# A change to a kernel

A Trainium2 kernel in Tile. Each change is traced through the code before it is run; then its result is given, and at the end why.

## The inputs

From the reference program:

~~~python
kernel_name = 'mk_perceiver_d2_seqx_r4_699a8a'
~~~

The reference program's inputs, by name, type and shape:

~~~text
x: float32 [16, 64, 256]
ctx_1024: float32 [16, 1024, 256]
fside_BxS2_0: float32 [16, 1024]
mask_BxS2_bf0: bool [16, 1024]
mask_BxS2_bk0: bool [16, 1024]
L0_xattn_Wq: float32 [256, 256]
L0_xattn_bq: float32 [256]
L0_xattn_Wkv: float32 [256, 512]
L0_xattn_bkv: float32 [512]
L0_xattn_Wout: float32 [256, 256]
L0_xattn_bout: float32 [256]
L0_attn_Wq: float32 [256, 256]
L0_attn_bq: float32 [256]
L0_attn_Wk: float32 [256, 256]
L0_attn_bk: float32 [256]
L0_attn_Wv: float32 [256, 256]
L0_attn_bv: float32 [256]
L0_ffn_w_router: float32 [256, 8]
L0_ffn_w1: float32 [8, 256, 1024]
L0_ffn_w2: float32 [8, 1024, 256]
L0_ffn_bias: float32 [1, 1, 256]
L1_xattn_Wq_w: float32 [256, 256]
L1_xattn_Wq_b: float32 [256]
L1_xattn_Wkv_w: float32 [512, 256]
L1_xattn_Wkv_b: float32 [512]
L1_xattn_out_w: float32 [256, 256]
L1_xattn_out_b: float32 [256]
L1_attn_w_qkv: float32 [256, 768]
L1_attn_w_proj: float32 [256, 256]
L1_attn_b_proj: float32 [256]
L1_ffn_w_gate: float32 [704, 256]
L1_ffn_w_up: float32 [704, 256]
L1_ffn_w_down: float32 [256, 704]
~~~

## The kernel

This version passes the check below. Parts that the changes do not touch are left out, as marked.

~~~python
from contextlib import ExitStack, contextmanager, nullcontext
import numpy as np
import concourse.bass as bass
import concourse.tile as tile
from concourse import mybir
from concourse._compat import with_exitstack
F32 = mybir.dt.float32
I32 = mybir.dt.int32
U32 = mybir.dt.uint32
U8 = mybir.dt.uint8
AF = mybir.ActivationFunctionType
ALU = mybir.AluOpType
AX = mybir.AxisListType
PSUM = bass.MemoryType.PSUM
DRAM = bass.MemoryType.DRAM
P = 128
B, SQ, SK, D = 16, 64, 1024, 256
H, HD = 16, 16
T = B * SQ
NT = T // P
KC = D // P
E, CAP, FF = 8, 256, 1024
AHEAD = 9
NI = 704
BLK = 16
EPS = 1e-5
BIG = 1e30
_CONSTS = {}
# ... lines 29 to 50 left out
NFIRST = _CONSTS["tri"][0]
NCONST = _CONSTS["iota"][0]
COLB = ("L0_xattn_bq", "L0_xattn_bk", "L0_xattn_bv", "L0_attn_bq", "L0_attn_bk", "L1_xattn_bq", "L1_xattn_bk", "L1_xattn_bv")
ROWB = ("L0_xattn_bout", "L0_attn_bv", "L0_ffn_bias", "L1_xattn_out_b", "L1_attn_b_proj")
def _constants():
    c = np.zeros((P, _n), np.float32)
    def put(name, value):
        a, b = _CONSTS[name]
        c[:, a:b] = value
# ... lines 60 to 98 left out
def kernel_body(ctx: ExitStack, tc: tile.TileContext, a: dict, out: bass.AP):
    nc = tc.nc
    cpool = ctx.enter_context(tc.tile_pool(name="cpool", bufs=1))
    xpool = ctx.enter_context(tc.tile_pool(name="xpool", bufs=1))
    small = ctx.enter_context(tc.tile_pool(name="small", bufs=3))
    dram = ctx.enter_context(tc.tile_pool(name="dram", bufs=1, space=DRAM))
    psum = {}
    @contextmanager
    def banks(own, lent=0):
        with ExitStack() as st:
            psum["w"] = st.enter_context(tc.tile_pool(name="ps_w", bufs=8 - own - lent, space=PSUM))
            if own:
                psum["o"] = st.enter_context(tc.tile_pool(name="ps_o", bufs=own, space=PSUM))
            yield
    def bank():
        return psum["w"].tile([P, 512], F32, name="psw")
    consts = cpool.tile([P, NCONST], F32, name="consts")
    nc.gpsimd.dma_start(consts[:, :NFIRST], a["consts"][:, :NFIRST])
    def const(name):
        lo, hi = _CONSTS[name]
        return consts[:, lo:hi] if lo < NCONST else consts2[:, lo - NCONST : hi - NCONST]
    ident = const("ident")
    eps = const("eps")
    xf = a["x"].rearrange("b s d -> (b s) d")
    of = out.rearrange("b s d -> (b s) d")
    x = [xpool.tile([P, D], F32, name=f"x_{n}") for n in range(NT)]
    colb = cpool.tile([P, KC * len(COLB)], F32, name="colb")
    def colbias(name, dt):
        j = KC * COLB.index(name) + dt
        return colb[:, j : j + 1]
    first_layer, self_weights, cross_weights = ExitStack(), ExitStack(), ExitStack()
    mid = first_layer.enter_context(tc.tile_pool(name="mid", bufs=1))
    ahead = first_layer.enter_context(tc.tile_pool(name="ahead", bufs=2))
    spool = self_weights.enter_context(tc.tile_pool(name="spool", bufs=1))
    wpool = cross_weights.enter_context(tc.tile_pool(name="wpool", bufs=1))
    consts2 = mid.tile([P, _n - NCONST], F32, name="consts2")
    NB0 = 3
    rowb = [
        mid.tile([P, D * NB0], F32, name="rowb0"),
        cpool.tile([P, D * (len(ROWB) - NB0)], F32, name="rowb1"),
    ]
    def rowbias(name):
        j = ROWB.index(name)
        k = j - NB0 if j >= NB0 else j
        return rowb[j >= NB0][:, D * k : D * (k + 1)]
    def weight(name, cols, eng, pool=cpool):
        w = pool.tile([P, KC, cols], F32, name=f"w_{name}")
        eng.dma_start(w, a[name].rearrange("(c p) n -> p c n", p=P))
        return w
    w0kv = wpool.tile([P, KC, 2 * D], F32, name="w_L0_xattn_Wkv")
    w0kv_in = a["L0_xattn_Wkv"].rearrange("(c p) n -> p c n", p=P)
# ... lines 150 to 154 left out
    soon, later = [], []
    for n in range(1, NT):
        soon.append((x[n], xf[n * P : (n + 1) * P, :]))
    w0o = wpool.tile([P, KC, D], F32, name="w_L0_xattn_Wout")
    soon.append((w0o, a["L0_xattn_Wout"].rearrange("(c p) n -> p c n", p=P)))
    soon.append((rowb[0], a["rowb"][: D * NB0].partition_broadcast(P)))
    soon.append((rowb[1], a["rowb"][D * NB0 :].partition_broadcast(P)))
    soon.append((consts[:, NFIRST:], a["consts"][:, NFIRST:NCONST]))
    soon.append((consts2, a["consts"][:, NCONST:]))
    def later_weight(name, cols, pool=cpool):
        w = pool.tile([P, KC, cols], F32, name=f"w_{name}")
        later.append((w, a[name].rearrange("(c p) n -> p c n", p=P)))
        return w
    wa = [later_weight(f"L0_attn_{s}", D, spool) for s in ("Wq", "Wk", "Wv")]
    wr = later_weight("L0_ffn_w_router", E, mid)
# ... lines 170 to 175 left out
    def evacuate(dst, src, vector=None):
        turn[0] += 1
        if turn[0] % 2 if vector is None else vector:
            nc.vector.tensor_copy(dst, src)
        else:
            nc.scalar.copy(dst, src)
    def layernorm(pool):
        mv = small.tile([P, NT, 2], F32, name="mv")
        for n in range(NT):
            st = small.tile([P, 6], F32, name="bnst")
            nc.vector.bn_stats(st, x[n])
            nc.vector.bn_aggr(mv[:, n, :], st)
        sd = small.tile([P, NT], F32, name="sd")
        nc.scalar.activation(sd, mv[:, :, 1], AF.Sqrt, bias=eps)
        rstd = small.tile([P, NT], F32, name="rstd")
        nc.vector.reciprocal(rstd, sd)
        xn = pool.tile([P, NT, D], F32, name="xn")
        for n in range(NT):
            nc.vector.tensor_scalar(
                xn[:, n, :], x[n], mv[:, n, 0:1], rstd[:, n : n + 1], ALU.subtract, ALU.mult
            )
        return xn
    made = {}
    def bare(n):
        for _ in range(n):
            yield
    def layernorm_rows(pool, n, name="xnr", vector=False):
        st = small.tile([P, 6], F32, name="bnst")
        nc.vector.bn_stats(st, x[n])
        mv = small.tile([P, 2], F32, name="mvr")
        nc.vector.bn_aggr(mv, st)
        va = small.tile([P, 1], F32, name="var")
        nc.vector.tensor_scalar(va, mv[:, 1:2], EPS, None, ALU.add)
        half = small.tile([P, 1], I32, name="half")
        nc.vector.tensor_scalar(half, va.bitcast(I32), 1, None, ALU.logical_shift_right)
        r = small.tile([P, 1], F32, name="rsd")
        nc.vector.tensor_scalar(r.bitcast(I32), half, -1.0, 1597463007.0, ALU.mult, ALU.add)
        t = small.tile([P, 1], F32, name="nwt")
        xn = pool.tile([P, D], F32, name=name)
        if vector:
            nc.vector.tensor_scalar(va, va, -0.5, None, ALU.mult)
            for _ in range(3):
                nc.vector.tensor_scalar(t, r, va, r, ALU.mult, ALU.mult)
                nc.vector.scalar_tensor_tensor(r, t, 1.5, r, ALU.add, ALU.mult)
            made[name] = nc.vector.tensor_scalar(xn, x[n], mv[:, 0:1], r, ALU.subtract, ALU.mult)
            return xn
        for _ in range(3):
            nc.gpsimd.tensor_scalar(t, r, va, r, ALU.mult, ALU.mult)
            nc.gpsimd.tensor_scalar(t, t, -0.5, 1.5, ALU.mult, ALU.add)
            nc.gpsimd.tensor_tensor(r, r, t, ALU.mult)
        made[name] = nc.gpsimd.tensor_scalar(xn, x[n], mv[:, 0:1], r, ALU.subtract, ALU.mult)
        yield
        yield
        yield
        return xn
    def transposed_rows(pool, xn, name="xTr"):
        pt = bank()
        for c in range(KC):
            nc.tensor.transpose(pt[:, c * P : (c + 1) * P], xn[:, c * P : (c + 1) * P], ident)
        xT = pool.tile([P, KC, P], F32, name=name)
        nc.scalar.copy(xT, pt[:, : 2 * P].rearrange("p (c t) -> p c t", c=KC))
        return xT
    def transposed(pool, xn, name, regroup=False):
        xT = pool.tile([P, KC, T], F32, name=name)
        for n in range(0, NT, 2):
            pt = bank()
            for c in range(KC):
                for j in range(2):
                    nc.tensor.transpose(
                        pt[:, (2 * c + j) * P : (2 * c + j + 1) * P],
                        xn[:, n + j, c * P : (c + 1) * P],
                        ident,
                    )
            if regroup:
                for c in range(KC):
# ... lines 251 to 253 left out
                    )
            else:
                evacuate(xT[:, :, n * P : (n + 2) * P], pt.rearrange("p (c t) -> p c t", c=KC))
        return xT
    def project_rows(n, oT, w, bias=None):
        pm = bank()
        for c in range(KC):
            nc.tensor.matmul(pm[:, :D], oT[:, c, :], w[:, c, :], start=(c == 0), stop=(c == KC - 1))
        if bias is None:
            nc.vector.tensor_tensor(x[n], pm[:, :D], x[n], ALU.add)
            return
        t = small.tile([P, D], F32, name="prow")
        nc.vector.tensor_tensor(t, pm[:, :D], bias, ALU.add)
        nc.gpsimd.tensor_tensor(x[n], x[n], t, ALU.add)
    def cross_attention(layer, wq, wkv, wo, bq, bk, bv, bo, mask, keep, bias, after, ready, arrive, idle):
        side = "right" if layer else "left"
        with ExitStack() as st:
            outer = st.enter_context(tc.tile_pool(name=f"xa0_{layer}", bufs=2, side=side, reuse_waits="tile"))
            two = st.enter_context(tc.tile_pool(name=f"xa2_{layer}", bufs=2, side=side, reuse_waits="tile"))
            ctxT, negb, kT, v, qm = {}, {}, {}, {}, {}
            NP = H // 2
            NK = SK // P
            single = st.enter_context(tc.tile_pool(name=f"xa1_{layer}", bufs=1, side=side, reuse_waits="tile"))
            bqm = single.tile([P, 2, KC], F32, name="bqm")
# ... lines 278 to 282 left out
            def load_context(b):
                if b < B and b not in ready and b not in ctxT:
                    ctxT[b] = two.tile([P, KC, SK], F32, name="ctxT")
                    nc.sync.dma_start(ctxT[b], a["ctxT"][b].rearrange("(c p) k -> p c k", p=P))
            def load_mask(b):
                m8 = outer.tile([P, SK], U8, name="m8")
                nc.sync.dma_start(m8, a[mask][b].partition_broadcast(P))
                nb = outer.tile([P, SK], F32, name="negb")
                if keep:
                    nc.gpsimd.tensor_scalar(nb, m8, -BIG, BIG, ALU.mult, ALU.add)
                else:
                    nc.gpsimd.tensor_scalar(nb, m8, BIG, 0.0, ALU.mult, ALU.add)
                if bias is not None:
                    for h in range(2):
                        cols = slice(h * 512, (h + 1) * 512)
                        ab = outer.tile([P, 512], F32, name="ab")
# ... lines 299 to 301 left out
            def load_keys(b):
                if b in ready:
                    kT[b] = outer.tile([P, KC, SK], F32, name="kT")
                    nc.sync.dma_start(kT[b], ready[b][0])
                    load_context(b + 1)
                    v[b] = outer.tile([P, NK, D], F32, name="v")
                    nc.sync.dma_start(v[b], ready[b][1])
                else:
                    load_context(b)
            def load(b):
                load_mask(b)
                load_keys(b)
            def project(b, step, vector=None):
                if step == 0:
                    kT[b] = outer.tile([P, KC, SK], F32, name="kT")
                    v[b] = outer.tile([P, NK, D], F32, name="v")
# ... lines 318 to 357 left out
            HK = SK // 2
            def sum_context(b):
                t = xsum[b] = ahead.tile([P, KC, SK], F32, name="actx").rearrange("p c (o k) -> p (c o) k", o=2)
                X = ctxT[b]
                for o, p0, p1 in (
                    (0, X[:, 0, HK:], X[:, 0, :HK]),
                    (1, X[:, 1, HK:], t[:, 0, :]),
                    (2, X[:, 1, HK:], X[:, 0, HK:]),
                    (3, t[:, 1, :], X[:, 1, :HK]),
                ):
                    nc.gpsimd.tensor_tensor(t[:, o, :], p0, p1, ALU.subtract)
            def project_seven(b, m, phase, part):
                X, t = ctxT[b], xsum[b]
                W = wkv.rearrange("p c (m d n) -> p c m d n", m=2, d=2)[:, :, m, :, :]
                def product(a_, x_):
                    pm = bank()
                    if m == 0:
                        nc.tensor.matmul(pm, a_, x_, start=True, stop=True)
                    else:
                        for q in range(4):
                            cols = slice(q * P, (q + 1) * P)
                            nc.tensor.matmul(pm[:, cols], x_[:, cols], a_, start=True, stop=True)
                    return pm
                def block(i, j):
                    if m == 0:
                        return kT[b][:, i, j * HK : (j + 1) * HK]
                    return v[b][:, 4 * j : 4 * j + 4, i * P : (i + 1) * P]
                def view(ap):
                    return ap if m == 0 else ap.rearrange("p (k d) -> p k d", k=4)
                def put(i, j, pm, other):
                    if m == 0:
                        nc.vector.scalar_tensor_tensor(
                            block(i, j), pm, colbias(bk, i), other, ALU.add, ALU.add
                        )
                    else:
                        nc.vector.tensor_tensor(block(i, j), view(pm), view(other), ALU.add)
                def put_far(i, j, pm, other):
                    stage = wdT.rearrange("p c n -> p (c n)")[:, i * HK : (i + 1) * HK]
                    if m == 0:
                        nc.scalar.activation(stage, pm, AF.Identity, bias=colbias(bk, i))
                    else:
                        nc.scalar.copy(stage, pm)
                    nc.gpsimd.tensor_tensor(block(i, j), view(stage), view(other), ALU.add)
                if (phase, part) == (0, 0):
                    if m == 0:
                        kT[b] = outer.tile([P, KC, SK], F32, name="kT")
                        v[b] = outer.tile([P, NK, D], F32, name="v")
                    s1[b, m] = ahead.tile([P, HK], F32, name="astage")
# ... lines 406 to 411 left out
                elif (phase, part) == (1, 0):
                    s5 = held[b, m] = ahead.tile([P, HK], F32, name="astage")
# ... lines 414 to 421 left out
            def queries(n):
                arrive(n, two, 1)
                xn = yield from layernorm_rows(single, n, "xnq", layer == 1 or n == 0)
                if layer:
                    nc.gpsimd.tensor_tensor(x[n], x[n], rowbias(bo), ALU.add)
                    yield from bare(6 if n else 0)
                xT = transposed_rows(single, xn, "xTq")
                yield from bare(3 if layer else 2)
                pm = bank()
                for dt in range(KC):
                    for c in range(KC):
                        nc.tensor.matmul(
                            pm[:, dt * P : (dt + 1) * P],
                            wq[:, c, dt * P : (dt + 1) * P],
                            xT[:, c, :],
                            start=(c == 0),
                            stop=(c == KC - 1),
                        )
                qm[n] = two.tile([P, KC, 2, 2, SQ], F32, name="qm")
                for dt in range(KC):
                    for j in range(2):
                        nc.scalar.activation(
                            qm[n][:, dt, :, j, :],
                            pm[:, dt * P : (dt + 1) * P].rearrange("p (b q) -> p b q", q=SQ),
                            AF.Identity,
                            scale=const("parq")[:, j : j + 1],
                            bias=bqm[:, j, dt : dt + 1],
                        )
            wide = st.enter_context(tc.tile_pool(name=f"xa3_{layer}", bufs=8, side=side, reuse_waits="tile"))
            turned = st.enter_context(tc.tile_pool(name=f"xa4_{layer}", bufs=8, side=side, reuse_waits="tile"))
            slots = [(b, dt, hf) for b in range(B) for dt in range(KC) for hf in range(2)]
            mn, sums, es, eT, po, osb = {}, {}, {}, {}, {}, {}
            NG = 4
            def scores(b, dt, hf):
                if dt == 0 and hf == 0:
                    mn[b] = two.tile([P, 2, NP], F32, name="mn")
                    sums[b] = two.tile([P, NP], F32, name="sums")
                if hf == 0:
                    for g in range(NG):
                        es[b, dt, g] = wide.tile([P, SK], F32, name="e")
                cols = slice(hf * 512, (hf + 1) * 512)
                sc = [bank() for _ in range(NG)]
                for g in range(NG):
                    r = 32 * g
                    nc.tensor.matmul(
# ... lines 467 to 469 left out
                        start=True,
                        stop=True,
                    )
                for g in range(NG):
                    pr = dt * NG + g
                    e = es[b, dt, g]
                    nc.vector.tensor_tensor_reduce(
# ... lines 477 to 479 left out
                        scale=1.0,
                        scalar=3e38 if hf == 0 else mn[b][:, 0, pr : pr + 1],
                        op0=ALU.add,
                        op1=ALU.min,
# ... lines 484 to 489 left out
            def transpose_keys(b, dt, k, vector):
                pt = bank()
                for g in range(NG):
                    nc.tensor.transpose(
                        pt[:, g * P : (g + 1) * P], es[b, dt, g][:, k * P : (k + 1) * P], ident
                    )
                eT[b, dt, k] = turned.tile([P, NG, P], F32, name="eT")
                evacuate(eT[b, dt, k], pt.rearrange("p (g q) -> p g q", g=NG), vector)
            def attend(b, dt, k):
                if dt == 0 and k == 0:
                    po[b] = psum["o"].tile([P, KC, P], F32, name="pso")
                e = eT.pop((b, dt, k))
                for g in range(NG):
                    pr = dt * NG + g
# ... lines 504 to 510 left out
            def outputs(b):
                n, half = b // 2, b % 2
                ot = two.tile([P, KC, P], F32, name="ot")
                evacuate(ot, po.pop(b), False)
                yield
                yield
                rec = two.tile([P, NP], F32, name="rec")
                nc.vector.reciprocal(rec, sums[b])
                if half == 0:
                    osb[n] = two.tile([P, NP, 2, HD], F32, name="osb")
                pq = bank()
                for c in range(KC):
                    nc.tensor.transpose(pq[:, c * P : (c + 1) * P], ot[:, c, :], ident)
                pov = pq[:, :D].rearrange("p (r j d) -> p r j d", j=2, d=HD)
                for j in range(2):
                    nc.vector.tensor_tensor(
                        osb[n][half * SQ : (half + 1) * SQ, :, j, :],
                        pov[j * SQ : (j + 1) * SQ, :, j, :],
                        rec[j * SQ : (j + 1) * SQ, :].unsqueeze(2).to_broadcast([SQ, NP, HD]),
                        ALU.mult,
                    )
                if half == 0:
                    return
                yield from bare(3 if layer else 2)
                pt = bank()
                rows = osb[n].rearrange("p r j d -> p (r j d)")
                for c in range(KC):
                    nc.tensor.transpose(pt[:, c * P : (c + 1) * P], rows[:, c * P : (c + 1) * P], ident)
                oT = two.tile([P, KC, P], F32, name="oT")
                for c in range(KC):
                    nc.vector.tensor_scalar(
                        oT[:, c, :], pt[:, c * P : (c + 1) * P], colbias(bv, c), None, ALU.add
                    )
                yield
                yield
                project_rows(n, oT, wo, None if layer else rowbias(bo))
            due = {}
            for b in range(1, B):
                if seven and b >= 2:
                    for m in range(2):
                        for phase in range(2):
                            due.setdefault(4 * b - 5 + 2 * m + phase, []).append((b, m, phase))
                elif b not in ready:
                    alone = b - 1 in ready and (b + 1 in ready or b + 1 == B)
                    for step in range(NP):
                        at = 4 * b - 6 + step if alone else 4 * b - 4 + step // 2
                        due.setdefault(max(0, at), []).append((b, step))
            chains = []
            def advance():
                for o in list(chains):
                    if next(o, o) is o:
                        chains.remove(o)
            def end(b):
                yield from outputs(b)
                if b % 2 == 1:
                    yield
                    yield from after(b // 2, two)
            if layer:
                for b in range(2):
                    with tc.high_priority(offset=700), tc.issue_after(made["yb", 1].ins):
                        load_mask(b)
                    with tc.high_priority(offset=700), tc.issue_after(made["yb", 3 + b].ins):
                        load_keys(b)
            else:
                load_keys(0)
                load_mask(0)
            with tc.manual_schedule(engines={mybir.EngineType.PE}):
                arrive(0, two, 0)
                chains.append(queries(0))
                if 0 not in ready:
                    project(0, 0)
                    advance()
                    project(0, 1)
                while chains:
                    advance()
                if not layer:
                    for w, source in soon[:2]:
                        nc.sync.dma_start(w, source)
# ... lines 589 to 592 left out
                scores(*slots[1])
                if 0 not in ready:
                    for step in range(2, NP):
                        project(0, step)
                for i in range(len(slots) + 1):
                    vector = i % 2 == 1
                    if i + 2 < len(slots):
                        scores(*slots[i + 2])
                    steps = due.pop(i, [])
                    for part in range(2):
                        for step in [s for s in steps if len(s) == 2][part::2]:
# ... lines 604 to 606 left out
                        if i < len(slots):
                            b, dt, hf = slots[i]
                            for k in (4 * hf + 2 * part, 4 * hf + 2 * part + 1):
                                transpose_keys(b, dt, k, vector and part == 0)
                                advance()
                    if i > 0:
                        b, dt, hf = slots[i - 1]
                        for k in range(4 * hf, 4 * hf + 4):
                            attend(b, dt, k)
                        if dt == KC - 1 and hf == 1:
                            chains.append(end(b))
                            next(chains[-1])
                    if i % 4 == 0 and i // 4 + 2 < B:
                        load(i // 4 + 2)
                        if seven:
                            sum_context(i // 4 + 2)
                        if i == 4:
                            for w, source in later:
                                nc.sync.dma_start(w, source)
                            later.clear()
                    if not layer and i == 4 * (B - 1) - 1:
                        for first in load_first:
                            load_ahead(first)
                    if i % 8 == 0 and i // 8 + 1 < NT:
                        arrive(i // 8 + 1, two, 0)
                    if i % 8 == 2 and i // 8 + 1 < NT:
                        chains.append(queries(i // 8 + 1))
                        next(chains[-1])
                while chains:
                    advance()
                    advance()
                    idle(1)
    def finish_rows(n, oT):
        pt = bank()
        for c in range(KC):
            nc.tensor.transpose(pt[:, c * P : (c + 1) * P], oT[:, c, n * P : (n + 1) * P], ident)
        nc.vector.tensor_tensor(x[n], pt[:, :D], x[n], ALU.add)
    def make_ahead(b):
        kd = dram.tile([P, KC, SK], F32, name=f"kd{b}")
        vd = dram.tile([P, SK // P, D], F32, name=f"vd{b}")
        ready[b] = (kd, vd)
        for step in range(8):
            pm = bank()
            s = ahead.tile([P, 512], F32, name="astage")
            if step < 4:
# ... lines 652 to 661 left out
                nc.sync.dma_start(kd[:, dt, cols], s)
            else:
                k = 2 * (step - 4)
                for j in range(2):
# ... lines 666 to 679 left out
    def load_ahead(b, put=nc.sync.dma_start):
        if b < AHEAD:
            actx[b] = ahead.tile([P, KC, SK], F32, name="actx")
            put(actx[b], a["ctxT"][b].rearrange("(c p) k -> p c k", p=P))
    for b in range(2):
        load_first.append(b)
    ahead_steps = (None for b in range(AHEAD) for _ in make_ahead(b))
    def fill(n):
        for _ in range(n):
            next(ahead_steps, None)
    def rotated(pool, xT, w, b, dt, cols, rot, cos, sin, L):
        pm = bank()
# ... lines 692 to 695 left out
        y = pool.tile([P, 512], F32, name="y")
        if b is None:
            nc.scalar.copy(y, pm)
        else:
            nc.scalar.activation(y, pm, AF.Identity, bias=colbias(b, dt))
        fill(1)
        pr = bank()
        nc.tensor.matmul(pr, rot, y, start=True, stop=True)
        shape = [P, 512 // L, L]
        yc = pool.tile([P, 512], F32, name="yc")
# ... lines 706 to 711 left out
        ys = pool.tile([P, 512], F32, name="ys")
# ... lines 713 to 717 left out
        )
        return yc, ys
    def column_attention(wq, wk, wv, bq, bk, bv, rot, cos, sin):
        with ExitStack() as st:
            one = st.enter_context(tc.tile_pool(name="ca1", bufs=1))
            with tc.tile_pool(name="ca0", bufs=1) as first:
                xn = layernorm(first)
                fill(1)
                xT = transposed(one, xn, "xT", True)
            two = st.enter_context(tc.tile_pool(name="ca2", bufs=2, reuse_waits="tile"))
            kz = one.tile([P, KC, SQ, 2, B], F32, name="kz")
            qT = one.tile([P, KC, T], F32, name="qT")
            vz = one.tile([P, SQ // 4, H // 2, 2, HD], F32, name="vz")
            oT = one.tile([P, KC, T], F32, name="oT")
            bz = one.tile([P, H // 2, 2, HD], F32, name="bz")
# ... lines 733 to 742 left out
            x2 = one.tile([P, KC, SQ, 2, B], F32, name="x2")
# ... lines 744 to 750 left out
            NG = 4
            NQ = 8
            def project(dt, hf):
                cols = slice(hf * 512, (hf + 1) * 512)
                yc, ys = rotated(two, xT, wk, bk, dt, cols, rot, cos, sin, B)
                nc.vector.tensor_tensor(yc, yc, ys, ALU.add)
                y3 = yc.rearrange("p (s l) -> p s l", l=B)
                seqs = slice(hf * 32, (hf + 1) * 32)
                nc.gpsimd.tensor_scalar(kz[:, dt, seqs, 0, :], y3, const("parq")[:, 0:1], 1.0, ALU.mult, ALU.mult)
                nc.scalar.activation(kz[:, dt, seqs, 1, :], y3, AF.Copy, scale=const("parq")[:, 1:2])
                yc, ys = rotated(two, xT, wq, bq, dt, cols, rot, cos, sin, B)
                nc.vector.tensor_tensor(qT[:, dt, cols], yc, ys, ALU.add)
# ... lines 763 to 785 left out
            def weights(hf):
                sc = [bank() for _ in range(NG)]
                for dt in range(KC):
                    for u in range(NQ):
                        for c in range(4):
                            for g in range(NG):
# ... lines 792 to 794 left out
                                nc.tensor.matmul(
                                    sc[g][32 * c : 32 * c + 32, o : o + B],
                                    kz[r, dt, s, :, :].rearrange("p j k -> p (j k)"),
                                    qT[r, dt, s * B : (s + 1) * B],
                                    start=True,
                                    stop=True,
                                )
                        if u % 4 == 3 and (dt, u) != (KC - 1, NQ - 1):
                            fill(1)
                W = NG * 256
                NB = W // B
                e = two.tile([P, W], F32, name="e")
                for g in range(NG):
                    nc.vector.transpose(e[:, g * 256 : (g + 1) * 256], sc[g][:, :256])
                e3 = e.rearrange("p (n k) -> p n k", k=B)
                wide = [P, NB, B]
                nc.vector.tensor_tensor(e3, e3, const("maskc").unsqueeze(1).to_broadcast(wide), ALU.add)
                mn = two.tile([P, NB], F32, name="mn")
                nc.vector.tensor_reduce(mn, e3, AX.X, ALU.min)
                nc.vector.tensor_tensor(e3, e3, mn.unsqueeze(2).to_broadcast(wide), ALU.subtract)
                nc.scalar.activation(e, e, AF.Exp, scale=-1.0)
                sums = two.tile([P, NB], F32, name="sums")
                nc.vector.tensor_reduce(sums, e3, AX.X, ALU.add)
                nc.vector.tensor_scalar(sums, sums, 1.0, None, ALU.add)
                nc.vector.reciprocal(sums, sums)
                nc.vector.tensor_tensor(e3, e3, sums.unsqueeze(2).to_broadcast(wide), ALU.mult)
                eT = two.tile([P, NG, KC, NQ, B], F32, name="eT")
                nc.vector.transpose(eT.rearrange("p g c u q -> p (g c u q)"), e)
                return eT
            def attend(hf, eT):
                po = [bank() for _ in range(4)]
                for dt in range(KC):
                    for u in range(NQ):
                        for g in range(NG):
                            for c in range(4):
                                r = slice(32 * c, 32 * c + 32)
                                o = (dt * NQ + u) * B
                                nc.tensor.matmul(
                                    po[c][32 * g : 32 * g + 32, o : o + B],
                                    vz[r, hf * NQ + u, dt * NG + g, :, :].rearrange("p j d -> p (j d)"),
                                    eT[r, g, dt, u, :],
                                    start=True,
                                    stop=True,
                                )
                        if u % 4 == 3 and (dt, u) != (KC - 1, NQ - 1):
                            fill(1)
                for c in range(4):
# ... lines 842 to 861 left out
            fill(2)
            for n in range(NT):
                finish_rows(n, oT)
    def fp4_tiles(pool, tag, most):
        return (
            pool.tile([P, most], F32, name=f"t{tag}"),
            pool.tile([P, most], F32, name=f"m{tag}"),
            pool.tile([P, most // BLK], F32, name=f"scl{tag}"),
            pool.tile([P, most // BLK], F32, name=f"rsc{tag}"),
        )
    def fp4(tiles, dst, src, rows, n, lo=0):
        nb = n // BLK
        shape = [rows, nb, BLK]
        t, m, scl, rsc = (
            tile_[:rows, lo // d : lo // d + n // d] for tile_, d in zip(tiles, (1, 1, BLK, BLK))
        )
        t3 = t.rearrange("p (g k) -> p g k", k=BLK)
        s3 = src.rearrange("p (g k) -> p g k", k=BLK)
        nc.vector.tensor_reduce(scl, s3, AX.X, ALU.max, apply_absolute_value=True)
        nc.vector.tensor_scalar(scl, scl, 1.0 / 6.0, 1e-12, ALU.mult, ALU.max)
        nc.vector.reciprocal(rsc, scl)
        nc.vector.tensor_scalar(rsc, rsc, 1.0 - 2.0**-23, None, ALU.mult)
        nc.vector.tensor_tensor(
            t3, s3, rsc.unsqueeze(2).to_broadcast(shape), ALU.mult
        )
        yield
        nc.vector.tensor_scalar(m.bitcast(I32), t.bitcast(I32), 0x7F800000, None, ALU.bitwise_and)
        nc.vector.tensor_scalar(m, m, 1.0, 1.5 * 2.0**22, ALU.max, ALU.mult)
        nc.vector.tensor_tensor(t, t, m, ALU.add)
        yield
        nc.vector.tensor_tensor(t, t, m, ALU.subtract)
        nc.vector.tensor_tensor(
            dst.rearrange("p (g k) -> p g k", k=BLK), t3, scl.unsqueeze(2).to_broadcast(shape), ALU.mult
        )
        yield
    def moe(between):
        with ExitStack() as st:
            one = st.enter_context(tc.tile_pool(name="moe1", bufs=1))
            two = st.enter_context(tc.tile_pool(name="moe2", bufs=2))
            four = st.enter_context(tc.tile_pool(name="moe4", bufs=4))
            rows0 = ExitStack()
            first = rows0.enter_context(tc.tile_pool(name="moe0", bufs=1))
            xn = layernorm(first)
            xd = dram.tile([T, D], F32, name="xd")
            nc.sync.dma_start(xd.rearrange("(n p) d -> p n d", p=P), xn)
            fill(4)
            xT = transposed(first, xn, "xT")
            fill(1)
            S3 = [P, NT, E]
            lg = bank()[:, : NT * E]
            for n in range(NT):
                for c in range(KC):
                    nc.tensor.matmul(
# ... lines 915 to 920 left out
            def tiny(name, shape=(P, NT), dtype=F32):
                return one.tile(list(shape), dtype, name=name)
            def wide8(t):
                return t.unsqueeze(2).to_broadcast(S3)
            vec = nc.vector
            fill(3)
# ... lines 927 to 938 left out
            for k in range(2):
# ... lines 940 to 948 left out
                if k == 0:
                    vec.scalar_tensor_tensor(sc, oh, -4.0, sc, ALU.mult, ALU.add)
                idx.append(ix)
                hot.append(oh)
            both = tiny("rt_both", S3)
            vec.tensor_tensor(both, hot[0], hot[1], ALU.add)
            bf = both.rearrange("p n e -> p (n e)")
            cnt = bank()
            nc.tensor.matmul(cnt[:, :64], const("tri"), bf, start=True, stop=True)
            nc.tensor.matmul(cnt[:, 64:128], const("ones"), bf, start=True, stop=True)
            tot = tiny("rt_tot", S3)
            vec.tensor_copy(tot, cnt[:, 64:128].rearrange("p (n e) -> p n e", e=E))
            rank = tiny("rt_rank", S3)
            vec.tensor_copy(rank, cnt[:, :64].rearrange("p (n e) -> p n e", e=E))
            for n in range(1, NT):
                if n > 1:
                    vec.tensor_tensor(tot[:, n - 1, :], tot[:, n - 1, :], tot[:, n - 2, :], ALU.add)
# ... lines 966 to 968 left out
            for k in range(2):
# ... lines 970 to 976 left out
                vec.scalar_tensor_tensor(place, far, -float(P), off, ALU.mult, ALU.add)
                both = tiny(f"rt_bo{k}", (P, NT, 2, E))
                vec.tensor_tensor(both[:, :, 0, :], hot[k], wide8(const("token")), ALU.mult)
                vec.tensor_tensor(both[:, :, 1, :], both[:, :, 0, :], wide8(far), ALU.mult)
                vec.tensor_tensor(both[:, :, 0, :], both[:, :, 0, :], both[:, :, 1, :], ALU.subtract)
                for n in range(NT):
                    at = four.tile([P, P], F32, name="at")
                    vec.tensor_scalar(at, const("iota"), place[:, n : n + 1], None, ALU.is_equal)
                    nc.tensor.matmul(
                        ids,
                        at,
                        both[:, n, :, :].rearrange("p j e -> p (j e)"),
                        start=(k == 0 and n == 0),
                        stop=(k == 1 and n == NT - 1),
                    )
# ... lines 992 to 995 left out
            def expert_rows(e):
                xe = two.tile([P, 2, D], F32, name="xe")
                for j in range(2):
                    nc.gpsimd.indirect_dma_start(
                        out=xe[:, j, :],
                        out_offset=None,
                        in_=xd,
                        in_offset=bass.IndirectOffsetOnAxis(ap=take[:, j * E + e : j * E + e + 1], axis=0),
                        bounds_check=T - 1,
                        oob_is_err=False,
                    )
                rows[e] = xe
# ... lines 1008 to 1021 left out
            def transposed_expert(e):
# ... lines 1023 to 1029 left out
                xeT = two.tile([P, KC, CAP], F32, name="xeT")
# ... lines 1031 to 1037 left out
            for e in range(E):
# ... lines 1039 to 1043 left out
                hT = two.tile([P, FF // P, CAP], F32, name="hT")
# ... lines 1045 to 1062 left out
                ye = two.tile([P, 2, D], F32, name="ye")
# ... lines 1064 to 1075 left out
    wgt = [cpool.tile([P, NT], F32, name=f"rt_w{k}") for k in range(2)]
    get = cpool.tile([P, 2, NT], U32, name="rt_get")
    gathered = {}
    def arrive(n, two, step):
        for k in range(2):
            if step == 0:
                g = gathered[n, k] = two.tile([P, D], F32, name="g")
# ... lines 1083 to 1098 left out
    yb = dram.tile([E * CAP, D], F32, name="yb")
    ew = {}
    ewpool = []
    def load_expert(e):
        w1 = ewpool[0].tile([P, KC, FF], F32, name="w1")
        nc.sync.dma_start(w1, a["L0_ffn_w1"][e].rearrange("(c p) f -> p c f", p=P))
        w2 = ewpool[0].tile([P, FF // P, D], F32, name="w2")
        nc.sync.dma_start(w2, a["L0_ffn_w2"][e].rearrange("(f p) d -> p f d", p=P))
        ew[e] = (w1, w2)
    RG = 8
    PG = NI // RG
    NCH = (NI + P - 1) // P
    wgT = cpool.tile([P, KC, NI], F32, name="wgT")
    wuT = cpool.tile([P, KC, NI], F32, name="wuT")
    wdT = cpool.tile([P, NCH, D], F32, name="wdT")
    def quantize_weights(step, pool):
        if step < 4:
# ... lines 1116 to 1118 left out
            raw = pool.tile([P, n], F32, name="qraw")[:PG]
# ... lines 1120 to 1122 left out
            q = pool.tile([P, n], F32, name="qres")[:PG]
# ... lines 1124 to 1136 left out
        elif step < 6:
            t = step - 4
            raw = pool.tile([P, 4 * D], F32, name="qraw")[:, :NI]
            nc.sync.dma_start(raw, a["L1_ffn_w_down"][t * P : (t + 1) * P, :])
            q = pool.tile([P, 4 * D], F32, name="qres")[:, :NI]
# ... lines 1142 to 1154 left out
    def last_layers(one):
        NG = 4
# ... lines 1157 to 1159 left out
        vzs = [one.tile([P, H // 2, 3, HD], F32, name=f"vz{i}") for i in range(2)]
        for vz in vzs:
            nc.gpsimd.memset(vz, 0.0)
        NH = NI // 2
        def row_attention(n, two):
# ... lines 1165 to 1180 left out
            yy = one.tile([P, 2, 512], F32, name="ra")
# ... lines 1182 to 1201 left out
            kT = one.tile([P, KC, P], F32, name="rkT")
            nc.vector.tensor_tensor(kT.rearrange("p c t -> p (c t)"), yc[:, 256:], y[:, 256:], ALU.add)
            nc.vector.tensor_tensor(yc[:, :256], yc[:, :256], y[:, :256], ALU.add)
            qm = one.tile([P, KC, 2, 2, SQ], F32, name="rqm")
# ... lines 1206 to 1218 left out
            for j in range(2):
                nc.scalar.copy(vz[:, :, 2 * j, :], pv[:, :, j, :])
            yield from bare(4)
            sc = [bank() for _ in range(NG)]
            for dt in range(KC):
                for i in range(2):
                    for g in range(NG):
                        r = slice(32 * g, 32 * g + 32)
                        o = (dt * 2 + i) * SQ
                        nc.tensor.matmul(
                            sc[g][:, o : o + SQ],
                            qm[r, dt, i, :, :].rearrange("p j q -> p (j q)"),
                            kT[r, dt, i * SQ : (i + 1) * SQ],
                            start=True,
                            stop=True,
                        )
            e = one.tile([P, NG, 4, SQ], F32, name="ra")
            for g in range(NG):
                s3 = sc[g][:, :256].rearrange("p (s l) -> p s l", l=SQ)
                mn = two.tile([P, 4], F32, name="rmn")
# ... lines 1239 to 1245 left out
            nc.scalar.activation(e2, e2, AF.Exp, scale=-1.0)
            yield from bare(3)
            eT = one.tile([P, KC, NG, P], F32, name="turned")
            for dt in range(KC):
# ... lines 1250 to 1256 left out
                evacuate(eT[:, dt, :, :], pt.rearrange("p (g q) -> p g q", g=NG), False)
            yield from bare(3)
            po = [bank() for _ in range(2)]
            for dt in range(KC):
# ... lines 1261 to 1282 left out
            oT = two.tile([P, KC, P], F32, name="oT")
            for i in range(2):
                rec = two.tile([P, P], F32, name="rrec")
                nc.vector.reciprocal(rec, po[i][:, P : 2 * P])
                nc.vector.tensor_tensor(
                    oT[:, :, i * SQ : (i + 1) * SQ],
                    po[i][:, :P].rearrange("p (t q) -> p t q", q=SQ),
                    rec.rearrange("p (t q) -> p t q", q=SQ),
                    ALU.mult,
                )
                yield
            yield from bare(2)
            project_rows(n, oT, wproj)
            yield
        def feed_forward(n, two):
            tok = slice(n * P, (n + 1) * P)
            alone = n == NT - 1
            xn = yield from layernorm_rows(two, n, "xnr", True)
            yield
            yield from fp4(fp4_tiles(one, "h", NI), xn, xn, P, D)
            yield from bare(2)
            xT = transposed_rows(two, xn)
            yield
            yield
            h = one.tile([P, NI], F32, name="h")
            hT = one.tile([P, NCH, P], F32, name="hT")
            def hidden(cols):
                w = cols.stop - cols.start
                pg = bank()[:, :w]
                pu = bank()[:, :w]
                for ps, wt in ((pg, wgT), (pu, wuT)):
                    for c in range(KC):
                        nc.tensor.matmul(
                            ps, xT[:, c, :], wt[:, c, cols], start=(c == 0), stop=(c == KC - 1)
                        )
                nc.scalar.activation(h[:, cols], pg, AF.Silu)
                nc.vector.tensor_tensor(h[:, cols], pu, h[:, cols], ALU.mult)
            def turn_hidden(g):
                pt = bank()
                for j in range(3):
                    w = min(P, NI - (g + j) * P)
                    nc.tensor.transpose(
                        pt[:w, j * P : (j + 1) * P], h[:, (g + j) * P : (g + j) * P + w], ident
                    )
                if g + 3 < NCH:
                    evacuate(hT[:, g : g + 3, :], pt[:, : 3 * P].rearrange("p (j t) -> p j t", j=3), False)
                else:
                    evacuate(hT[:, g : g + 2, :], pt[:, : 2 * P].rearrange("p (j t) -> p j t", j=2), False)
                    w = NI - (g + 2) * P
                    evacuate(hT[:w, g + 2, :], pt[:w, 2 * P : 3 * P], False)
            py = None
            def down(g):
                for j in range(g, g + 3):
                    w = min(P, NI - j * P)
                    nc.tensor.matmul(py, hT[:w, j, :], wdT[:w, j, :], start=(j == 0), stop=(j == NCH - 1))
            halves = [slice(0, 3 * P), slice(3 * P, NI)]
            if alone:
                hidden(halves[0])
                tiles = fp4_tiles(one, "h", NI)
                first = fp4(tiles, h[:, halves[0]], h[:, halves[0]], P, 3 * P)
                next(first)
                hidden(halves[1])
                for _ in first:
                    pass
                turn_hidden(0)
                py = bank()[:, :D]
                down(0)
                for _ in fp4(tiles, h[:, halves[1]], h[:, halves[1]], P, NI - 3 * P, 3 * P):
                    pass
                turn_hidden(3)
                down(3)
            else:
                tiles = fp4_tiles(one, "h", NI)
                hidden(halves[0])
                yield
                yield from fp4(tiles, h[:, halves[0]], h[:, halves[0]], P, 3 * P)
                hidden(halves[1])
                yield
                turn_hidden(0)
                yield
                yield from fp4(tiles, h[:, halves[1]], h[:, halves[1]], P, NI - 3 * P, 3 * P)
                yield from bare(3)
                turn_hidden(3)
                yield from bare(3)
                py = bank()[:, :D]
                down(0)
                down(3)
            y = small.tile([P, D], F32, name="prow")
            nc.vector.tensor_tensor(y, py, x[n], ALU.add)
            nc.sync.dma_start(of[tok, :], y)
        def chain(n, two):
            yield from row_attention(n, two)
            yield from feed_forward(n, two)
        return chain
    def nothing(n, two):
        return iter(())
    with first_layer:
        with self_weights:
            with cross_weights, banks(1):
                cross_attention(
                    0, w0q, w0kv, w0o, "L0_xattn_bq", "L0_xattn_bk", "L0_xattn_bv", "L0_xattn_bout",
                    "mask_BxS2_bf0", False, None, nothing, {}, lambda n, two, step: None, fill,
                )
            with banks(0), tc.manual_schedule(engines={mybir.EngineType.PE}):
                column_attention(
                    *wa, "L0_attn_bq", "L0_attn_bk", rowbias("L0_attn_bv"),
                    const("rot0"), const("cos0"), const("sin0"),
                )
        with (
            tc.tile_pool(name="ew", bufs=2) as pool,
            banks(0),
            tc.tile_pool(name="qw", bufs=1) as qpool,
            tc.manual_schedule(engines={mybir.EngineType.PE}),
        ):
            ewpool.append(pool)
            load_expert(0)
            load_expert(1)
            pending = []
            def between(e):
                while pending:
                    next(pending.pop(), None)
                if e < 6:
                    pending.append(quantize_weights(e, qpool))
                    next(pending[0])
            moe(between)
            fill(8 * AHEAD)
    with banks(1), tc.tile_pool(name="ll1", bufs=1, reuse_waits="tile") as one:
        cross_attention(
            1, w1q, w1kv, w1o, "L1_xattn_bq", "L1_xattn_bk", "L1_xattn_bv", "L1_xattn_out_b",
            "mask_BxS2_bk0", True, "fside_BxS2_0", last_layers(one), ready, arrive, lambda n: None,
        )
def _layout(inputs):
    i = {k: np.asarray(v) for k, v in inputs.items()}
    def col(v):
        return v.reshape(KC, P).T
    bias = {
        "L0_xattn_bq": i["L0_xattn_bq"],
# ... lines 1420 to 1445 left out
    for n in ("L0_attn_Wq", "L0_attn_Wk", "L0_attn_Wv", "L1_xattn_Wq_w", "L1_xattn_Wkv_w", "L1_xattn_out_w"):
        arrays[n] = i[n].T
    return {n: np.ascontiguousarray(v) for n, v in arrays.items()}
def kernel(**inputs):
    import concourse.bacc as _bacc
    from concourse.bass_utils import run_bass_kernel_spmd as _run
    nc = _bacc.Bacc("TRN2", target_bir_lowering=False, num_devices=1)
    arrays, args = {}, {}
    for name, v in _layout(inputs).items():
        arrays[f"in_{name}_dram"] = v
        args[name] = nc.dram_tensor(f"in_{name}_dram", v.shape, mybir.dt.from_np(v.dtype), kind="ExternalInput").ap()
    out = nc.dram_tensor("out_0_dram", (B, SQ, D), F32, kind="ExternalOutput").ap()
    with tile.TileContext(nc) as tc:
        kernel_body(tc, args, out)
    r = _run(nc, [arrays], core_ids=[0])
    return r.results[0]["out_0_dram"]
~~~

## The check

Each version is built for the chip and then run in the instruction-level simulator with its race detector on. The run must end, and the outputs must be finite and agree with the reference within bounds. A version can fail by a data race, a semaphore race, a deadlock, NaN or inf, wrong values, a read of memory that it has not written, or a refusal by the build. The simulator fills memory that was never written with NaN and refuses most reads of bytes that still belong to an earlier tile. Tile gives a tile its slot at its first write; tiles of one tag take their slots in the order in which the code first writes them, while other ready work may be reordered; a deadlock over slots is found when the kernel is built. The race detector takes semaphore waits and drains, with what follows from them, as order. Queue order serves between TensorE's matmuls and transposes, except in the row-tile case below; on another engine it does not order a compute instruction's write after an earlier compute instruction's read, whatever the distance. It also counts as data races, when nothing orders them, two engines on one PSUM bank and 32-partition quadrant, reads included; two matmuls from different row tiles of one tiling mode into one bank and quadrant; and two Pool instructions in which different Q7 cores both read or both write the same 16 partitions, the cores being counted from each operand's start partition. A wait on an engine's compute instruction covers its earlier compute instructions. Most reads of SBUF or PSUM bytes last written under another tensor's name are refused, padding included.

## Change 1, to the kernel above

~~~diff
--- before.py
+++ after.py
@@ -196,9 +196,11 @@
             )
         return xn
     made = {}
+    slots_left = [True]
     def bare(n):
         for _ in range(n):
-            yield
+            if slots_left[0]:
+                yield
     def layernorm_rows(pool, n, name="xnr", vector=False):
         st = small.tile([P, 6], F32, name="bnst")
         nc.vector.bn_stats(st, x[n])
@@ -632,7 +634,19 @@
                     if i % 8 == 2 and i // 8 + 1 < NT:
                         chains.append(queries(i // 8 + 1))
                         next(chains[-1])
+                slots_left[0] = not layer
+                turns = 0
                 while chains:
+                    if layer:
+                        turns += 1
+                        last = chains.pop()
+                        with tc.high_priority(offset=500):
+                            alive = next(last, last) is not last
+                        for _ in range(2 if turns > 5 else 1):
+                            advance()
+                        if alive:
+                            chains.append(last)
+                        continue
                     advance()
                     advance()
                     idle(1)
@@ -890,7 +904,7 @@
         nc.vector.tensor_tensor(t, t, m, ALU.add)
         yield
         nc.vector.tensor_tensor(t, t, m, ALU.subtract)
-        nc.vector.tensor_tensor(
+        made["fp4"] = nc.vector.tensor_tensor(
             dst.rearrange("p (g k) -> p g k", k=BLK), t3, scl.unsqueeze(2).to_broadcast(shape), ALU.mult
         )
         yield
@@ -1300,6 +1314,7 @@
             xn = yield from layernorm_rows(two, n, "xnr", True)
             yield
             yield from fp4(fp4_tiles(one, "h", NI), xn, xn, P, D)
+            made["rows", n] = made["fp4"]
             yield from bare(2)
             xT = transposed_rows(two, xn)
             yield
@@ -1342,6 +1357,9 @@
                 first = fp4(tiles, h[:, halves[0]], h[:, halves[0]], P, 3 * P)
                 next(first)
                 hidden(halves[1])
+                made["gates"] = True
+                yield
+                yield
                 for _ in first:
                     pass
                 turn_hidden(0)
@@ -1360,8 +1378,16 @@
                 yield
                 turn_hidden(0)
                 yield
-                yield from fp4(tiles, h[:, halves[1]], h[:, halves[1]], P, NI - 3 * P, 3 * P)
+                second = fp4(tiles, h[:, halves[1]], h[:, halves[1]], P, NI - 3 * P, 3 * P)
+                if n == NT - 2:
+                    while ("rows", NT - 1) not in made:
+                        yield
+                    with tc.issue_after(made["rows", NT - 1].ins):
+                        next(second)
+                yield from second
                 yield from bare(3)
+                while n == NT - 2 and "gates" not in made:
+                    yield
                 turn_hidden(3)
                 yield from bare(3)
                 py = bank()[:, :D]
~~~

### Trace

1. The hunks, in order.
 - `bare` yields only while `slots_left[0]` is true. This is Python state and touches no buffer.
 - The drain loop of `cross_attention` sets `slots_left[0] = not layer`. For layer 1 it pops the last chain, steps it under `high_priority`, and advances the others once, or twice when `turns > 5`.
 - `fp4` records its last Vector instruction in `made["fp4"]`.
 - `feed_forward` stores that as `made["rows", n]`.
 - The `alone` branch (n = 7) sets `made["gates"]` after both `hidden` calls and yields twice.
 - The other branch, for n = 6, holds `second` until `("rows", 7)` exists and issues its first part under `tc.issue_after(made["rows", NT - 1].ins)`. It then holds `turn_hidden(3)` until `"gates"`. The tags concerned include `th`, `mh`, `sclh`, `rsch`, `h`, `hT` and `psw`.

2. `bare` in layer 0. `slots_left` starts as `[True]`, and the drain of layer 0 writes `not None`, which is True. Every yield there stays as before. In layer 1 it becomes False only after the slot loop. This closes without effect on memory.

3. Which chains are alive when the layer-1 drain begins? `slots` has 16·2·2 = 64 entries. `end(b)` is appended at i = 4b + 4, so `end(13)` (n = 6) comes at i = 56, `end(14)` at 60 and `end(15)` (n = 7) at 64. Each i below 64 calls `advance()` four times. Chain 6 therefore gets 1 + 7·4 = 29 steps before the drain. `end(14)` has half 0, yields twice and returns, so it is gone. Chain 7 has had one `next`. It is the last in `chains`, so `chains.pop()` picks it.

4. Can the Python loops spin for ever? Chain 6 may sit in `while ("rows", NT - 1) not in made: yield`. Chain 7 is stepped once per turn whatever chain 6 does, so it reaches `made["rows", n]` and then `made["gates"] = True`. When chain 7 ends, `alive` is False, and a chain still alive would become the popped one. Tracing terminates.

5. Where is chain 6 when chain 7 reaches its row quantization? The yields inside `row_attention` are partly left out, but both chains run the same code. Chain 6 has passed the nine yields of `outputs(13)` and `end` (2 + 3 + 2 + 2); chain 7 has passed one. Without `bare`, chain 7 has five more such yields to make before `row_attention`, so it is at least five unconditional yields behind. Chain 6 is stepped at least once per turn, and twice after turn 5.

 From its row `fp4` to its first-half `fp4`, chain 6 has only three unconditional yields: two after `transposed_rows` and one after `hidden(halves[0])`. So chain 6's first-half `fp4` is traced before chain 7's row `fp4`, whatever the omitted yields are.

6. Is `made["rows", 7]` really chain 7's instruction? `fp4` sets `made["fp4"]` and then yields once, and chain 6 might overwrite the entry in that gap. Let h be the omitted unconditional yields of `row_attention`. Chain 7 needs about 12 + h steps to get there. By then chain 6 has had about 5 + 2·(7 + h) = 19 + 2h steps. Even from the start of `row_attention` it needs about 13 + h to finish its first half. Chain 6 is by then spinning in the new `while`, so the entry is chain 7's final `tensor_tensor` writing its `xn`.

7. The `h` tag. The pool is `tc.tile_pool(name="ll1", bufs=1, reuse_waits="tile")`, so chain 7's `h` must wait until chain 6's `h` is released, that is, after `turn_hidden(3)` of chain 6. That call is traced after chain 7's gate matmuls. Does TensorE, held in written order, block? The matmuls of `hidden(halves[0])` and `hidden(halves[1])` write PSUM only: two `psw` tiles each, four of the 7 buffers (8 − 1). One more bank serves the transposes of `turn_hidden(3)`. TensorE can go past the gates to chain 6's transposes, which free `h` for the waiting `Silu`. No cycle follows from `h` alone.

8. The fp4 tiles. Chain 6 calls `tiles = fp4_tiles(one, "h", NI)` once and uses the same tuple for both halves. The first half writes columns from 0; `second` passes `lo = 3 * P`, and `fp4` slices `tile_[:rows, lo // d : lo // d + n // d]` of the same tiles. So chain 6's `sclh`, `rsch`, `th` and `mh` stay in use from the first half through the last instruction of `second`.

 Chain 7's rows call `fp4(fp4_tiles(one, "h", NI), xn, xn, P, D)`. The pool and the names are the same, with `bufs=1`, so each tag has one slot.

9. Does the slot order meet the new edge? By step 5 chain 6's tiles are first written before chain 7's row tiles, so chain 6 holds the slots. Chain 7's first write, `nc.vector.tensor_reduce(scl, s3, ...)`, needs the `sclh` slot. That slot is freed only after every access to chain 6's `sclh`, including the reduce, the scale and the final multiply of `second`.

 The first part of `second` is traced inside `with tc.issue_after(made["rows", NT - 1].ins)`, so its Vector instructions may issue only after chain 7's last row multiply. That multiply reads `t3` and `scl`, which follow from the reduce waiting for the slot. The cycle is: chain 7 `scl` write → release of chain 6 `sclh` → `second` → chain 7 last row multiply → chain 7 `scl` write.

10. Could a reordering escape it? The scheduler could otherwise have put `second` before chain 7's rows, since DVE is not in `manual_schedule(engines={PE})`. The `issue_after` edge forbids exactly that. Giving chain 7 its slot first would require its write to precede chain 6's first half, against the written order of one tag. `high_priority` changes ranking among ready work and frees no slot.

11. Remaining places. The new Vector instructions have the same operands as before, with no new engine or memory. `turn_hidden(3)` behind `"gates"` depends on `second`, so TensorE would stall behind the same cycle. The Trainium skill's page on debugging hangs lists an unsatisfiable set of dependencies as a usual cause; here the set is fixed when the kernel is scheduled.

12. Weighing. The cycle of step 9 rests on printed lines: one slot per tag, one tuple shared by both halves, and an explicit edge from chain 7's rows to chain 6's second half. The omitted yields do not change the order. Nothing else found comes earlier, since a schedule must exist before any race or value. The forecast is a deadlock over the `sclh`/`rsch`/`th` slots, found at the build.

Verdict before the run: it deadlocks (chance of passing: 8 in 100).

### Result

The version deadlocked.

~~~text
DeadlockException: Deadlock detected!
Tile sclh_15805 (needed by I-15807, InstTensorReduce from kernel.py::894) is waiting for a slot of tag 'sclh' (without tag= or offset=, a tile's tag is its name) of pool 'll1' (bufs=1); all of that tag's slots are held by sclh_15669.
If the tiles on a line above must be live at the same time, raise bufs= for their tag or give some of them another tag.
  line 1484, in kernel: with tile.TileContext(nc) as tc:
~~~

## Trying a fix

Step 9 found this cycle: `sclh_15805`, for I-15807 at line 894, is chain 7's row scale; `sclh_15669` is chain 6's, holding the one slot of `ll1`. Chain 6's second half needs its own tuple, so the first half's tiles are released before the rows; this adds no space.

~~~diff
--- before.py
+++ after.py
@@ -1379,5 +1379,5 @@
                 turn_hidden(0)
                 yield
-                second = fp4(tiles, h[:, halves[1]], h[:, halves[1]], P, NI - 3 * P, 3 * P)
+                second = fp4(fp4_tiles(one, "h", NI), h[:, halves[1]], h[:, halves[1]], P, NI - 3 * P, 3 * P)
                 if n == NT - 2:
                     while ("rows", NT - 1) not in made:
~~~

The slots now pass from chain 6's first half to chain 7's rows, to chain 6's second half, to chain 7's halves. Chain 6 first writes the new `mh` before chain 7's `next(first)`, so all four tags keep this order. The `h` wait comes next: four gate banks, one transpose bank and `py` fit in seven. Left-out lines could still hide another cycle, but the printed order shows none. Chance of passing: 84 in 100.

The patched version passed the check.

The pass confirms that the build now finds an order with one slot per fp4 tag, and that chain 7's `h` can stay on its single slot; the patched version was not run on a chip. The patch cures the fault and keeps both `issue_after` and the `"gates"` hold. The `alone` branch still shares one tuple over two halves, but no new edge holds its second half.

## Why change 1 failed

Tile frees a slot only after the last access to the tile that holds it. With `bufs=1`, work needed for that access cannot itself wait for the tag's next tile. The message and the pool's declaration agree with the rule. Before the change the same tags and shared tuple were there, but no edge made `second` wait for chain 7's rows, so the slot could be freed first.

On a chip. The build stops while the instructions are being ordered, so no program exists and nothing reaches a chip.

The trace in hindsight. Step 9 decided it, with the slot order of step 5 and the shared tuple of step 8. Step 2's `not None` is `not 0`: the first call passes `layer` as 0, and the value True stands. Step 5 is wrong in counts. "2 + 3 + 2 + 2" is 2 + 3 + 2 + 1 = 8: `end` has one `yield` before `yield from after`. "five more such yields" is four. "only three unconditional yields" omits `fp4`'s own: six from its row `fp4`'s start, so "whatever the omitted yields are" was not proved. Step 8's "through the last instruction of `second`" fails for `rsch` and `mh`: `rsch` ends at the `t3` multiply, `mh` at the subtract. Steps 5 and 6 assume that `row_attention`'s left-out yields are the same for both chains. Step 11 speaks of new Vector instructions; the diff adds none. Step 7's view that `h` alone makes no cycle is borne out: the patched version keeps chain 7's `h` on its one slot and passed.

To carry over. When a change adds an ordering edge from one generator's instructions to another's, list the tags whose slots both use: if the instruction made to wait must finish before a slot is freed, and the instruction it waits for depends on a later tile of that tag that can get no other slot, the build deadlocks.
